# A change to a kernel

A Trainium2 kernel in raw Bass. Each change is traced through the code before it is run; then its result is given, and at the end why.

## The reference

~~~python
import numpy as np
import jax
import jax.numpy as jnp
def _softmax(x, axis=-1):
    return jax.nn.softmax(x, axis=axis)
def _gelu(x):
    return jax.nn.gelu(x, approximate=True)
def _silu(x):
    return jax.nn.silu(x)
def _sigmoid(x):
    return jax.nn.sigmoid(x)
def _layernorm(x, axis=-1, eps=1e-05):
    m = jnp.mean(x, axis=axis, keepdims=True)
    v = jnp.var(x, axis=axis, keepdims=True)
    return (x - m) / jnp.sqrt(v + eps)
def _scatter_add(tgt, idx, src, axis=0):
    return tgt.at[idx].add(src)
def _segment_sum(src, seg, n):
    return jax.ops.segment_sum(src, seg, n)
kernel_name = 'mk_gnn_ffn_d1_gnn_r8_331f6f'
def setup_inputs(seed: int=0):
    np.random.seed(seed)
    _w = jnp.asarray
    def _rec_inputs():
        import jax
        import jax.numpy as jnp
        _gk = jax.random.key(seed)
        x = -8.776e-05 + 1 * jax.random.normal(jax.random.fold_in(_gk, 1), (1250, 512), jnp.float32)
        _s = jax.random.randint(jax.random.fold_in(_gk, 2), (10000,), 0, 1250, jnp.int32)
        _d = jax.random.randint(jax.random.fold_in(_gk, 3), (10000,), 0, 1250, jnp.int32)
        _loop = jnp.arange(1250, dtype=jnp.int32)
        src = jnp.concatenate([_s, _d, _loop])
        dst = jnp.concatenate([_d, _s, _loop])
        _o = jnp.argsort(dst, stable=True)
        src = src[_o]
        dst = dst[_o]
        return (x, src, dst)
    x, src, dst = _rec_inputs()
    def _L0_gnn_setup():
        import jax, jax.numpy as jnp
        import numpy as np
        N = 1250
        D = 512
        H = 4 * D
        E = 20000
        K = 8
        DELTA = D // K
        def _gcn_conv(x, W, b, src, dst, norm, n):
            msgs = x[src] * norm[:, None]
            agg = jax.ops.segment_sum(msgs, dst, num_segments=n)
            return agg @ W + b
        key = jax.random.key(seed)
        k0, k1, k2, k3, k4, k5 = jax.random.split(key, 6)
        x_all = jax.random.normal(k0, (N, D), dtype=jnp.float32)
        edge_index = jax.random.randint(k1, (2, E), 0, N, dtype=jnp.int64)
        s1 = 1.0 / np.sqrt(D)
        s2 = 1.0 / np.sqrt(H)
        W1 = jax.random.uniform(k2, (D, H), jnp.float32, -s1, s1)
        b1 = jnp.zeros((H,), jnp.float32)
        W2 = jax.random.uniform(k3, (H, D), jnp.float32, -s2, s2)
        b2 = jnp.zeros((D,), jnp.float32)
        return {'x_all': x_all, 'max_iter': 10, 'ix': 0, 'edge_index': edge_index, 'aug_loss': 0, 'W1': W1, 'b1': b1, 'W2': W2, 'b2': b2}
    _L0_gnn_all = _L0_gnn_setup()
    _L0_gnn_in = {k: v for k, v in _L0_gnn_all.items() if k in ('W1', 'b1', 'W2', 'b2')}
    del _L0_gnn_all
    def _L0_ffn_setup():
        import jax, jax.numpy as jnp
        import numpy as np
        B, S, D = (8, 512, 512)
        E, K, M = (16, 2, 1024)
        key = jax.random.key(seed)
        ks = jax.random.split(key, 5)
        return {'x': jax.random.normal(ks[0], (B, S, D), dtype=jnp.float32), 'wg': jax.random.normal(ks[1], (D, E), dtype=jnp.float32) * D ** (-0.5), 'w0': jax.random.normal(ks[2], (E, D, M), dtype=jnp.float32) * D ** (-0.5), 'w1': jax.random.normal(ks[3], (E, D, M), dtype=jnp.float32) * D ** (-0.5), 'wo': jax.random.normal(ks[4], (E, M, D), dtype=jnp.float32) * M ** (-0.5)}
    _L0_ffn_all = _L0_ffn_setup()
    _L0_ffn_in = {k: v for k, v in _L0_ffn_all.items() if k in ('wg', 'w0', 'w1', 'wo')}
    del _L0_ffn_all
    return {'x': x, 'src': src, 'dst': dst, 'L0_gnn_W1': _L0_gnn_in['W1'], 'L0_gnn_b1': _L0_gnn_in['b1'], 'L0_gnn_W2': _L0_gnn_in['W2'], 'L0_gnn_b2': _L0_gnn_in['b2'], 'L0_ffn_wg': _L0_ffn_in['wg'], 'L0_ffn_w0': _L0_ffn_in['w0'], 'L0_ffn_w1': _L0_ffn_in['w1'], 'L0_ffn_wo': _L0_ffn_in['wo']}
def reference(x, src, dst, L0_gnn_W1, L0_gnn_b1, L0_gnn_W2, L0_gnn_b2, L0_ffn_wg, L0_ffn_w0, L0_ffn_w1, L0_ffn_wo):
    import jax
    import jax.numpy as jnp
    def _L0_gnn_ref(x_all, max_iter, ix, edge_index, aug_loss, W1, b1, W2, b2):
        import jax, jax.numpy as jnp
        import numpy as np
        N = 1250
        D = 512
        H = 4 * D
        E = 20000
        K = 8
        DELTA = D // K
        def _gcn_conv(x, W, b, src, dst, norm, n):
            msgs = x[src] * norm[:, None]
            agg = jax.ops.segment_sum(msgs, dst, num_segments=n)
            return agg @ W + b
        n = x_all.shape[0]
        loop = jnp.arange(n, dtype=edge_index.dtype)
        src = jnp.concatenate([edge_index[0], loop])
        dst = jnp.concatenate([edge_index[1], loop])
        deg = jax.ops.segment_sum(jnp.ones_like(src, dtype=x_all.dtype), dst, num_segments=n)
        dinv = jnp.where(deg > 0, jax.lax.rsqrt(deg), 0.0)
        norm = dinv[src] * dinv[dst]
        x = _gcn_conv(x_all, W1, b1, src, dst, norm, n)
        z = jax.nn.relu(x)
        z = _gcn_conv(z, W2, b2, src, dst, norm, n)
        zk = z.reshape(n, K, DELTA)
        nrm = jnp.sqrt(jnp.sum(zk * zk, axis=2, keepdims=True))
        zk = zk / jnp.maximum(nrm, 1e-12)
        return zk.reshape(n, D)
    def _L0_ffn_ref(x, wg, w0, w1, wo):
        import jax, jax.numpy as jnp
        import numpy as np
        B, S, D = (8, 512, 512)
        E, K, M = (16, 2, 1024)
        gate_logits = jnp.einsum('bsd,de->bse', x, wg)
        top_vals, top_idx = jax.lax.top_k(gate_logits, K)
        top_w = jax.nn.softmax(top_vals.astype(jnp.float32), axis=-1).astype(x.dtype)
        dense_w = jnp.sum(jax.nn.one_hot(top_idx, E, dtype=x.dtype) * top_w[..., None], axis=-2)
        out = jnp.zeros_like(x)
        for e in range(E):
            h = jax.nn.silu(x @ w0[e]) * (x @ w1[e])
            out = out + dense_w[..., e:e + 1] * (h @ wo[e])
        return out
    edge_index = jnp.stack([src, dst])
    x = x + _L0_gnn_ref(_layernorm(x, axis=-1), 10, 0, edge_index, 0, L0_gnn_W1, L0_gnn_b1, L0_gnn_W2, L0_gnn_b2)
    x = x + _L0_ffn_ref(_layernorm(x, axis=-1)[None], L0_ffn_wg, L0_ffn_w0, L0_ffn_w1, L0_ffn_wo)[0]
    return x
_drawn_inputs = setup_inputs
def setup_inputs(seed=0):
    import zlib
    import numpy as np
    out = dict(_drawn_inputs(seed))
    spreads = {'L0_gnn_b1': (0.0, 0.1), 'L0_gnn_b2': (0.0, 0.1)}
    factors = {}
    for name, (base, spread) in spreads.items():
        noise = np.random.default_rng([zlib.crc32(name.encode()), seed]).standard_normal(out[name].shape)
        drawn = base * np.exp(spread * noise) if base else spread * noise
        out[name] = jnp.asarray(drawn.astype(out[name].dtype))
    for name, factor in factors.items():
        out[name] = (out[name] * factor).astype(out[name].dtype)
    return out
~~~

## The kernel

This version passes the check below. Parts that the changes do not touch are left out, as marked.

~~~python
from contextlib import ExitStack
import concourse.bass as bass
from concourse import mybir
F32 = mybir.dt.float32
F32R = mybir.dt.float32r
F16 = mybir.dt.float16
BF16 = mybir.dt.bfloat16
I32 = mybir.dt.int32
ALU = mybir.AluOpType
ACT = mybir.ActivationFunctionType
AX_X = mybir.AxisListType.X
P = 128
GROUP = 64
LN_EPS = 1e-5
NORM_EPS = 1e-12
SLOTS = 224
SB = SLOTS - P
NO_NODE = 1300
Y_RING = 3
def gnn_moe_kernel(nc, x, src, dst, W1, b1, W2, b2, wg, w0, w1, wo, out):
    N, D = x.shape
    H = W1.shape[1]
    NE = src.shape[0]
    X, _, M = w0.shape
    NT = -(-N // P)
    NP = NT * P
    LAST = N - (NT - 1) * P
    KT, HT, MT = D // P, H // P, M // P
    G = D // GROUP
    ET = -(-NE // P)
# ... lines 31 to 33 left out
    U = 4
    EC = ET + 2 * U
    BMAX = (2 * N + X * SLOTS) // SLOTS
    NIDX = BMAX + 1
    BPE = -(-N // SLOTS)
    NCH = [(0, 512), (512, 512), (1024, NP - 1024)]
    CCH = [(0, 512), (512, 512), (1024, N - 1024)]
    ZC = 256
    NZ = NP // ZC
    HQ = 2
    HG = HT // HQ
# ... lines 45 to 51 stand in the diff
            return ctx.enter_context(nc.sbuf_tensor(name, shape, dt))
        def sem(name):
            return ctx.enter_context(nc.semaphore(name))
        ARENA = 192512
        arena = ctx.enter_context(nc.sbuf_tensor("arena", [P, ARENA], mybir.dt.uint8))
        arena_base = nc.sbuf_base - ARENA
        def at(name, offset, shape, dt=F32):
            return nc.alloc_sbuf_tensor_at(name, shape, dt, offset=arena_base + offset)
        CT = at("CT", 0, [P, NT, NP])
        CTr = at("CTr", 0, [P, NT, NP], F32R)
        erow = at("erow", 0, [P, 4, P], I32)
# ... lines 63 to 97 left out
        xt = at("xt", 51200, [P, NT, D])
        zn = at("zn", 71680, [P, 2, D])
        sq = at("sq", 75776, [P, 2, D])
        x_re = at("x_re", 79872, [P, 2, D])
        xn2 = at("xn2", 83968, [P, 2, D])
        xnT = at("xnT", 88064, [P, D])
# ... lines 104 to 109 stand in the diff
        raw = at("raw", 146432, [P, 3, KT * 512])
        xT_r = at("xT_r", 171008, [P, KT, SLOTS], F32R)
        hT_r = at("hT_r", 174592, [P, MT, SLOTS], F32R)
        hT_l = at("hT_l", 181760, [P, MT, SLOTS], F32R)
        hT_b = at("hT_b", 188928, [P, MT, SLOTS], BF16)
        sil = at("sil", 92160, [P, 2, SLOTS])
        h_f = at("h_f", 93952, [P, 2, SLOTS])
        grow = at("grow", 95744, [P, 2, D])
        ysb = at("ysb", 99840, [P, 2, D])
        xT_b = at("xT_b", 83968, [P, KT, SLOTS], BF16)
        xT_l = at("xT_l", 85760, [P, KT, SLOTS], BF16)
# ... lines 121 to 129 left out
        ones = sb("ones", [P, P])
        upper = sb("upper", [P, P])
# ... lines 132 to 134 left out
        span_c = sb("span_c", [P, 4])
        run_table = sb("run_table", [1, 3, 16], I32)
        mv = sb("mv", [P, NT, 2])
# ... lines 138 to 140 left out
        crowded = sb("crowded", [1, 2], I32)
        small = sb("small", [P, 12, NT])
        dinv = sb("dinv", [P, NT])
        scl = sb("scl", [P, NT])
        b1c = sb("b1c", [P, HT])
# ... lines 146 to 163 stand in the diff
        idx_now = sb("idx_now", [P, 2], I32)
        ps = ctx.enter_context(nc.psum_tensor("ps", [P, 8, 512], F32))
        consts = sem("consts")
        zero_set = sem("zero_set")
        y_zeroed = sem("y_zeroed")
# ... lines 169 to 176 left out
        span_ready = sem("span_ready")
# ... lines 178 to 186 left out
        rsqrt_in, rsqrt_out = sem("rsqrt_in"), sem("rsqrt_out")
# ... lines 188 to 212 left out
        y_split = sem("y_split")
# ... lines 214 to 219 left out
        gate_ps = sem("gate_ps")
        st_xn = [sem("st_xn0"), sem("st_xn1")]
        exp_in = sem("exp_in")
        exp_out = sem("exp_out")
        routes = sem("routes")
# ... lines 225 to 233 stand in the diff
        xT_done = sem("xT_done")
        ld_raw = [sem(f"ld_raw{i}") for i in range(3)]
        prep_act, prep_dve, prep_pool = sem("prep_act"), sem("prep_dve"), sem("prep_pool")
        xT_round = sem("xT_round")
        wo_used = sem("wo_used")
# ... lines 239 to 256 left out
        FIRST = [W0A, W1A, W0B, W1B]
        EACH = [WOA, WOB, W0A, W1A, W0B, W1B]
        RAW_SLOTS = 3
# ... lines 260 to 263 left out
        FREE = [
            lambda b: lambda e: e.wait_ge(wo_used, b + 1),
            lambda b: lambda e: e.wait_ge(yb_ps, b + 1),
            lambda b: lambda e: e.wait_ge(gu_ps, b * MT + MT // 2),
            lambda b: lambda e: e.wait_ge(gu_ps, b * MT + MT // 2),
# ... lines 269 to 275 stand in the diff
                    engine.value_load(run_table[0:1, 2, bass.ds(t, 1)], min_val=0, max_val=(NT - 1) * -(-ET // U)))
        def edge_column(first, i, j):
            return nc.s_assert_within(first + i * U + j, 0, EC - 2, skip_runtime_bounds_check_because="the last group ends at EC or before")
        block = ctx.enter_context(nc.Block())
        @block.sync
        def _(sp):
# ... lines 282 to 291 left out
            sp.dma_start(x_in[0:LAST, NT - 1, :], x[(NT - 1) * P:N, :]).then_inc(ld_x, 16)
            sp.dma_start(b1c[:, :], b1.rearrange("(h p) -> p h", p=P), allow_slow_non_contiguous=True).then_inc(ld_small, 16)
            sp.dma_start(b2b[:, :], b2.rearrange("(a d) -> a d", a=1).broadcast_to([P, D])).then_inc(ld_small, 16)
            sp.dma_start(wgs[:, :, :], wg.rearrange("(k p) e -> p k e", p=P)).then_inc(ld_small, 16)
            sp.wait_ge(zero_set, 1)
            sp.dma_start(y_rows[X * SLOTS:BMAX * SLOTS, :].rearrange("(p j) d -> p j d", p=SLOTS // 2),
                         zero_row[0:SLOTS // 2, :].unsqueeze(1).broadcast_to([SLOTS // 2, 2 * (BMAX - X), D])).then_inc(y_zeroed, 16)
            def load_group(g):
                sp.dma_start(raw1[:, :, :], W1[:, bass.ds(g * (HQ * P), HQ * P)].rearrange("(k p) h -> p k h", p=P)).then_inc(ld_w1, 16)
                sp.dma_start(raw2[:, :, :], W2[bass.ds(g * (HQ * P), HQ * P), :].rearrange("(h p) d -> p h d", p=P)).then_inc(ld_w2, 16)
# ... lines 302 to 310 left out
            sp.wait_ge(y_split, NT)
# ... lines 312 to 329 left out
            with sp.Fori(0, n_blocks) as b:
                own = sp.value_load(block_expert[0:1, bass.ds(b, 1)], min_val=0, max_val=X - 1)
                nxt = sp.value_load(block_expert[0:1, bass.ds(b + 1, 1)], min_val=0, max_val=X - 1)
                for i, piece in enumerate(EACH):
                    slot = (len(FIRST) + i) % RAW_SLOTS
                    before = (FIRST + EACH)[:len(FIRST) + i - RAW_SLOTS + 1]
                    if before[-1] in BY_DVE:
                        sp.wait_ge(prep_dve, b * count(EACH, BY_DVE) + count(before, BY_DVE))
                    if before[-1] in BY_POOL:
                        sp.wait_ge(prep_pool, b * count(EACH, BY_POOL) + count(before, BY_POOL) + 1)
                    sp.dma_start(raw[:, slot, :].rearrange("p (k m) -> p k m", m=512),
                                 piece[2](own if i < 2 else nxt)).then_inc(ld_raw[slot], 16)
            for t in range(NT):
                sp.wait_ge(comb, t + 1)
                n = P if t < NT - 1 else LAST
                sp.dma_start(out[t * P:t * P + n, :], xt[0:n, t, :]).then_inc(st_out, 16)
            sp.wait_ge(st_out, 16 * NT)
        @block.gpsimd
        def _(pool):
            g = nc.gpsimd
            g.memset(erow[:, :, :], NO_NODE).then_inc(edge_pad, 1)
            g.iota(iota_n[:, :], pattern=[[1, NP]], base=0, channel_multiplier=0,
                   allow_small_or_imprecise_dtypes=True).then_inc(consts, 1)
            g.memset(ident[:, :], 0.0).then_inc(consts, 1)
            g.memset(ones[:, :], 1.0).then_inc(consts, 1)
            g.memset(upper[:, :], 1.0).then_inc(consts, 1)
            g.memset(valid[:, :], 1.0).then_inc(consts, 1)
            g.memset(loops[:, :], 0.0).then_inc(consts, 1)
            g.memset(minus_half[:, :], -0.5).then_inc(consts, 1)
            pool.wait_ge(consts, 7)
            g.affine_select(out=ident[:, :], in_=ident[:, :], compare_op=ALU.not_equal, fill=1.0, base=0,
                            pattern=[[-1, P]], channel_multiplier=1).then_inc(consts, 1)
            g.affine_select(out=upper[:, :], in_=upper[:, :], compare_op=ALU.is_ge, fill=0.0, base=-1,
                            pattern=[[1, P]], channel_multiplier=-1).then_inc(consts, 1)
            g.affine_select(out=valid[:, :], in_=valid[:, :], compare_op=ALU.is_ge, fill=0.0, base=N - 1,
                            pattern=[[-P, NT]], channel_multiplier=-1).then_inc(consts, 1)
            pool.wait_ge(consts, 10)
            g.tensor_copy(ident_h, ident[:, :]).then_inc(consts, 1)
            g.memset(ecol[:, :, ET:EC], NO_NODE).then_inc(consts, 1)
            for q in range(2):
                g.iota(tlo[:, q, :], pattern=[[P, NT]], base=q * (P - 1), channel_multiplier=0,
# ... lines 371 to 408 stand in the diff
            n_blocks = pool.value_load(block_expert[0:1, 33:34], min_val=2, max_val=BMAX)
            def fetch(b):
                pool.wait_ge(g_trans, b + 1)
                g.tensor_copy(idx_now[:, 0:1], idx_all[:, 0, bass.ds(b, 1)]).then_inc(idx_ready, 1)
                g.tensor_copy(idx_now[0:SB, 1:2], idx_all[0:SB, 1, bass.ds(b, 1)]).then_inc(idx_ready, 1)
                pool.wait_ge(idx_ready, b * 2 + 2)
                hold(0)
                g.indirect_dma_start(out=grow[:, 0, :], out_offset=None, in_=xn_rows,
                                     in_offset=bass.IndirectOffsetOnAxis(ap=idx_now[:, 0:1], axis=0)).then_inc(gath_a, 16)
                g.indirect_dma_start(out=grow[0:SB, 1, :], out_offset=None, in_=xn_rows,
                                     in_offset=bass.IndirectOffsetOnAxis(ap=idx_now[0:SB, 1:2], axis=0)).then_inc(gath_b, 16)
            def rest(piece, stream, b):
                m, half, _ = piece
                pool.wait_ge(prep_act, b * len(EACH) + stream + 1)
                g.tensor_tensor(w_l[:, m, half, :], raw[:, stream % RAW_SLOTS, :],
                                w_r[:, m, half, :].bitcast(F32), ALU.subtract).then_inc(prep_pool, 1)
            fetch(0)
            rest(W1B, 3, 0)
            with pool.Fori(0, n_blocks) as b:
                fetch(b + 1)
# ... lines 429 to 434 stand in the diff
            for t in range(NT):
                n = P if t < NT - 1 else LAST
                if t >= Y_RING:
                    pool.wait_ge(comb, t - Y_RING + 1)
                for k in range(2):
                    g.indirect_dma_start(out=ygath[0:n, t % Y_RING, k, :], out_offset=None, in_=y_rows,
                                         in_offset=bass.IndirectOffsetOnAxis(ap=sloti[0:n, k, t:t + 1], axis=0)
                                         ).then_inc(ygat[t % Y_RING], 16)
        @block.scalar
        def _(act):
            s = nc.scalar
            def c_tile(t, par):
# ... lines 447 to 449 left out
                s.activation(crow[:, par, 0:N], ps[:, 3 * par:3 * par + 3, :].rearrange("p a n -> p (a n)")[:, 0:N],
                             ACT.Copy, accum_out=deg[:, bass.ds(t, 1)]).then_inc(c_row, 1)
# ... lines 452 to 560 left out
            with act.Fori(0, n_blocks) as b:
# ... lines 562 to 574 left out
                act.dma_start(y_rows[bass.ds(b * SLOTS, P), :], ysb[:, 0, :]).then_inc(st_ya, 16)
                act.dma_start(y_rows[bass.ds(b * SLOTS + P, SB), :], ysb[0:SB, 1, :]).then_inc(st_yb, 16)
        @block.vector
        def _(v):
            V = nc.vector
            steps = [0]
            def then(ins):
                steps[0] += 1
                ins.then_inc(dve, 1)
                v.wait_ge(dve, steps[0])
# ... lines 585 to 599 left out
            v.wait_ge(consts, CONSTS)
            for q in range(2):
                V.tensor_scalar(rel[:, q, :], tlo[:, 1, :], spans[:, 0, q:q + 1], None, ALU.is_ge)
                then(V.tensor_scalar(rel[:, 2 + q, :], tlo[:, 0, :], spans[:, 1, q:q + 1], None, ALU.is_le))
            V.tensor_tensor(rel[:, 0:2, :], rel[:, 0:2, :], rel[:, 2:4, :], ALU.mult).then_inc(rel_ready, 1)
# ... lines 605 to 607 left out
            v.wait_ge(rel_t, 1)
            for q in range(2):
                then(V.tensor_tensor(jval[0:NT, q, 0:ET], ps[0:NT, 1, 0:ET], jidx[0:NT, q, 0:ET], ALU.mult))
                then(V.tensor_reduce(span_c[0:NT, q:q + 1], jval[0:NT, q, 0:ET], AX_X, ALU.max))
            then(V.tensor_scalar(span_c[0:NT, 1:2], span_c[0:NT, 1:2], -1.0, 256.0, ALU.mult, ALU.add))
            then(V.tensor_scalar(span_c[0:NT, 1:2], span_c[0:NT, 1:2], float(ET - 1), None, ALU.min))
            then(V.tensor_tensor(span_c[0:NT, 2:3], span_c[0:NT, 0:1], span_c[0:NT, 1:2], ALU.subtract))
            then(V.tensor_scalar(span_c[0:NT, 2:3], span_c[0:NT, 2:3], U + 1.0, U / 2 - 0.5, ALU.max, ALU.add))
            then(V.tensor_scalar(span_c[0:NT, 3:4], span_c[0:NT, 2:3], 1.0 / U, float(1 << 23), ALU.mult, ALU.add))
            V.tensor_scalar(span_c[0:NT, 2:3], span_c[0:NT, 3:4], -float(1 << 23), None, ALU.add).then_inc(span_ready, 1)
            v.wait_ge(table_t, 1)
            V.tensor_copy(run_table[0:1, :, 0:NT], ps[0:1, 1, 0:48].rearrange("p (a n) -> p a n", a=3)[:, :, 0:NT]).then_inc(table_ready, 1)
            v.wait_ge(table_ready, 1)
            then(V.tensor_copy(dst_h[:, :], ecol[:, 1, :]))
            with v.Fori(0, NT) as t:
                first, groups, base = read_run(v, t)
                with v.Fori(0, groups) as i:
                    g = base + i
                    for j in range(0, U, 2):
                        v.wait_ge(oh_free, g * 2 + (j // 2 + 1))
                        V.tensor_tensor(oh_dst[:, bass.ds(g % 2 * (U * P) + j * P, 2 * P)].rearrange("p (j n) -> p j n", j=2),
                                        iota_n[:, bass.ds(t * P, P)].unsqueeze(1).broadcast_to([P, 2, P]),
                                        dst_h[:, bass.ds(edge_column(first, i, j), 2)].unsqueeze(2).broadcast_to([P, 2, P]),
                                        ALU.is_equal)
                        for k in (j, j + 1):
                            last = V.tensor_scalar(oh_src[:, bass.ds(g % 2 * (U * NP) + k * NP, N)], iota_n[:, 0:N],
                                                   ecol[:, 0, bass.ds(edge_column(first, i, k), 1)], None, ALU.is_equal)
                        last.then_inc(oh_ready, 1)
            v.wait_ge(ln_squared, NT)
            V.tensor_scalar(small[:, 1, :], ln_sq[:, :], 1.0 / D, LN_EPS, ALU.mult, ALU.add).then_inc(rsqrt_in, 1)
            v.wait_ge(c_row, NT + 2)
            V.tensor_reduce(most[:, 0:1], deg[:, :], AX_X, ALU.max).then_inc(crowd_in, 1)
            V.tensor_scalar(small[:, 2, :], deg[:, :], 1.0, None, ALU.max).then_inc(rsqrt_in, 1)
            v.wait_ge(rsqrt_out, 2)
            for t in range(NT):
                V.tensor_scalar(diag[:, t * P:(t + 1) * P], ident[:, :], dinv[:, t:t + 1], None,
                                ALU.mult).then_inc(diag_ready, 1)
            V.tensor_tensor(scl[:, :], dinv[:, :], small[:, 0, :], ALU.mult).then_inc(scl_ready, 1)
# ... lines 646 to 649 left out
            def make_xs(t):
                if t >= 3:
                    v.wait_ge(xs_ready, t - 2)
                V.tensor_scalar(xs_f[:, t % 3, :], x_in[:, t, :], ln_neg[:, t:t + 1], scl[:, t:t + 1], ALU.add,
                                ALU.mult).then_inc(xs_made, 1)
            def split_xs(t):
                v.wait_ge(xs_round, t + 1)
                V.tensor_tensor(xs_l[:, t, :], xs_f[:, t % 3, :], xs_r[:, t, :].bitcast(F32), ALU.subtract).then_inc(xs_ready, 1)
# ... lines 658 to 687 left out
            for lo, w in NCH:
                for m in range(KT):
                    v.wait_ge(agg_ps, n + 1)
                    V.tensor_tensor(agg_f[:, n % 2, 0:w], ps[:, n % 8, 0:w], dinv_row[:, lo:lo + w],
                                    ALU.mult).then_inc(agg_scaled, 1)
# ... lines 693 to 695 left out
                    V.tensor_tensor(agg_l[:, m, lo:lo + w], agg_f[:, n % 2, 0:w], agg_r[:, m, lo:lo + w].bitcast(F32),
                                    ALU.subtract).then_inc(agg_done, 1)
                    n += 1
            def hidden(g, c):
                for h in range(HQ):
# ... lines 701 to 704 left out
                    V.tensor_tensor(z_l[:, c % 2, h, :], z_f[:, h, :], z_r[:, c % 2, h, :].bitcast(F32),
                                    ALU.subtract).then_inc(z_done, 1)
            def add_up(g, c):
                for t in (2 * c, 2 * c + 1):
                    v.wait_ge(y_ps, g * NT + (t + 2))
                    V.tensor_tensor(yacc[:, t, :], ps[:, 4 + t % 4, :], yacc[:, t, :], ALU.add).then_inc(y_done, 1)
                    if isinstance(g, int):
                        v.wait_ge(y_round, t + 1)
                        V.scalar_tensor_tensor(y_l[:, t, :], yacc[:, t, :], dinv[:, t:t + 1], y_r[:, t, :].bitcast(F32),
                                               ALU.mult, ALU.subtract).then_inc(y_split, 1)
# ... lines 715 to 726 left out
                add_up(HG - 1, c - 1)
            add_up(HG - 1, NZ - 1)
            v.wait_ge(ld_small, 48)
            def take_z(t):
                v.wait_ge(o_ps, t + 1)
# ... lines 732 to 761 stand in the diff
            c3 = c16[:, :].rearrange("p (t e) -> p t e", e=X)
            over = lambda ap: ap.unsqueeze(2).broadcast_to([P, NT, X])
            then(V.tensor_copy(gate[:, 0, :], ps[:, 5, 0:LW]))
            for k in range(2):
                then(V.tensor_reduce(tops[:, k, :], g3(k), AX_X, ALU.max))
                then(V.tensor_tensor(g3(2), g3(k), over(tops[:, k, :]), ALU.is_equal))
                then(V.tensor_tensor(g3(3), g3(2), c3, ALU.mult))
                then(V.tensor_reduce(tops[:, 7, :], g3(3), AX_X, ALU.max))
                then(V.tensor_tensor(g3(4 + k), c3, over(tops[:, 7, :]), ALU.is_equal))
                if k == 0:
# ... lines 772 to 807 stand in the diff
            then(V.tensor_reduce(bef[0:1, 0:32], bt, AX_X, ALU.add))
            then(V.tensor_scalar(bef[0:1, 0:32], bef[0:1, 0:32], float(X - 1), None, ALU.min))
# ... lines 810 to 815 stand in the diff
                m, half, _ = piece
                lo, hi = (0, KT * 512) if part is None else (part * KT * 256, (part + 1) * KT * 256)
                if part in (None, 0):
                    v.wait_ge(ld_raw[stream % RAW_SLOTS], (b * (len(EACH) // RAW_SLOTS) + stream // RAW_SLOTS + 1) * 16)
                    free(v)
                ins = V.tensor_copy(w_b[:, m, half, lo:hi], raw[:, stream % RAW_SLOTS, lo:hi])
                if piece not in BY_POOL:
                    if part in (None, 1):
                        v.wait_ge(prep_act, b * len(EACH) + stream + 1)
                    if part is None:
                        ins = V.tensor_tensor(w_l[:, m, half, :], raw[:, stream % RAW_SLOTS, :],
                                              w_r[:, m, half, :].bitcast(F32), ALU.subtract)
# ... lines 828 to 832 left out
            def take_xT(b):
# ... lines 834 to 837 left out
                V.tensor_tensor(xT_l[:, :, P:SLOTS], ps[:, 1, 0:KT * SB].rearrange("p (k n) -> p k n", k=KT),
                                xT_r[:, :, P:SLOTS].bitcast(F32), ALU.subtract).then_inc(xT_done, 1)
# ... lines 840 to 842 left out
            with v.Fori(0, n_blocks) as b:
                for m in range(MT):
                    v.wait_ge(silu_done, b * MT + m + 1)
                    V.tensor_tensor(h_f[:, m % 2, :], ps[:, 4 + m % 2, 0:SLOTS], sil[:, m % 2, :], ALU.mult).then_inc(h_done, 1)
# ... lines 847 to 851 left out
                    V.tensor_tensor(hT_l[:, m, :], h_f[:, m % 2, :], hT_r[:, m, :].bitcast(F32), ALU.subtract).then_inc(h_split, 1)
# ... lines 853 to 866 left out
        def _(pe):
            T = nc.tensor
            pe.wait_ge(consts, CONSTS)
            pe.wait_ge(edge_rows, 1)
            for q in range(4):
                last = T.transpose(ps[:, 0, q * P:(q + 1) * P], erowf[:, q, :], ident[:, :])
# ... lines 873 to 877 left out
            for j, (c, rhs) in enumerate(((1, ident), (2, ident), (2, upper))):
                last = T.matmul(ps[0:1, 1, 16 * j:16 * j + NT], span_c[0:NT, c:c + 1], rhs[0:NT, 0:NT],
# ... lines 880 to 882 left out
            def count_edges(par, g, start):
                for j in range(U):
                    if j % 2 == 0:
                        pe.wait_ge(oh_ready, g * 2 + (j // 2 + 1))
                    for q, (lo, w) in enumerate(CCH):
                        last = T.matmul(ps[:, 3 * par + q, 0:w], oh_dst[:, bass.ds(g % 2 * (U * P) + j * P, P)],
# ... lines 889 to 892 left out
            def run_of(t):
                groups = pe.value_load(run_table[0:1, 1, bass.ds(t, 1)], min_val=2, max_val=-(-ET // U))
# ... lines 895 to 906 left out
            def turn(t, par):
                pe.wait_ge(c_row, t + 3)
                for q, n in enumerate((4, 4, 2)):
                    pe.wait_ge(ct_done, t * 3 + max(q, 1))
                    for a in range(n):
                        k = 4 * q + a
                        last = T.transpose(ps[:, 6 + q % 2, a * P:(a + 1) * P], crow[:, par, k * P:(k + 1) * P], ident[:, :])
# ... lines 914 to 927 left out
            for q, (lo, w) in enumerate(NCH):
                last = T.matmul(ps[:, 4 + q, 0:w], ones[:, :], diag[:, lo:lo + w], start=True, stop=True)
# ... lines 930 to 932 left out
            def aggregate_in(parts, counts, as_type):
                for q, (lo, w) in enumerate(NCH):
# ... lines 935 to 938 left out
                    for k in range(NT):
# ... lines 940 to 943 left out
                        for m in range(KT):
                            for part in parts:
                                last = T.matmul(ps[:, (q * KT + m) % 8, 0:w], as_type(part[:, k, m * P:(m + 1) * P]), counts[:, k, lo:lo + w],
# ... lines 947 to 953 left out
            def layer_1(g, c):
                nodes = slice(c * ZC, (c + 1) * ZC)
                for h in range(HQ):
                    cols = slice(h * P, (h + 1) * P)
                    for k in range(KT):
                        for w, a in ((W1_r, agg_r), (W1_b, agg_l), (W1_l, agg_b)):
                            last = T.matmul(ps[:, (c * HQ + h) % 4, 0:ZC], w[:, k, cols], a[:, k, nodes],
                                            start=k == 0 and w is W1_r, stop=k == KT - 1 and w is W1_l)
                    last.then_inc(z_ps, 1)
            def layer_2(g, c):
                pe.wait_ge(z_done, g * (NZ * HQ) + ((c + 1) * HQ + 2))
                for a in range(2):
                    t = 2 * c + a
                    pe.wait_ge(y_done, g * NT + max(t - 3, 0) + 1)
                    for h in range(HQ):
                        for z, w in ((z_r, W2_r), (z_l, W2_r), (z_b, W2_l)):
                            last = T.matmul(ps[:, 4 + t % 4, :], z[:, c % 2, h, a * P:(a + 1) * P], w[:, h, :],
                                            start=h == 0 and z is z_r, stop=h == HQ - 1 and z is z_b)
                    last.then_inc(y_ps, 1)
# ... lines 973 to 984 left out
            def gate_tile(t):
                pe.wait_ge(xn_done, t + 1)
                for k in range(KT):
                    last = T.transpose(ps[:, 3 + t % 2, k * P:(k + 1) * P], xn2[:, t % 2, k * P:(k + 1) * P], ident[:, :])
                last.then_inc(xnT_ps, 1)
                pe.wait_ge(xnT_done, t + 1)
                for k in range(KT):
# ... lines 992 to 1004 stand in the diff
                    last.then_inc(o_ps, 1)
                    if t >= 2:
                        gate_tile(t - 2)
            with pe.If(is_crowded == 0):
                aggregate_out((y_r, y_l), CTr, lambda part: part)
            with pe.Else():
                aggregate_out((y_r, y_l), CT, lambda part: part.bitcast(F32))
# ... lines 1012 to 1019 stand in the diff
                for k in range(KT):
                    T.transpose(ps[:, 0, k * P:(k + 1) * P], grow[:, 0, k * P:(k + 1) * P], ident[:, :])
                for k in range(KT):
                    last = T.transpose(ps[:, 1, k * SB:(k + 1) * SB], grow[0:SB, 1, k * P:(k + 1) * P], ident[0:SB, 0:SB])
                last.then_inc(g_trans, 1)
# ... lines 1025 to 1027 left out
            with pe.Fori(0, n_blocks) as b:
                pe.wait_ge(xT_done, b + 1)
                for m in range(MT):
# ... lines 1031 to 1037 left out
                    for mat, bank in ((0, 2), (1, 4)):
                        for k in range(KT):
                            cols = slice(k * HM + col, k * HM + col + P)
                            for w, a in ((w_r, xT_r), (w_b, xT_l), (w_l, xT_b)):
                                last = T.matmul(ps[:, bank + m % 2, 0:SLOTS], w[:, mat, half, cols], a[:, k, :],
                                                start=k == 0 and w is w_r, stop=k == KT - 1 and w is w_l)
                    last.then_inc(gu_ps, 1)
                turn_rows(b + 1)
                pe.wait_ge(yb_done, b * 2 + 2)
                for m in range(MT):
# ... lines 1048 to 1053 left out
                    for bank, lo, n in ((6, 0, P), (7, P, SB)):
                        for h, w in ((hT_r, w_r), (hT_l, w_r), (hT_b, w_l)):
                            last = T.matmul(ps[0:n, bank, :], h[:, m, lo:lo + n], w[:, 2, half, j * D:(j + 1) * D],
# ... lines 1057 to 1076 left out
~~~

## The check

Each version is built for the chip and then run in the instruction-level simulator with its race detector on. The run must end, and the outputs must be finite and agree with the reference within bounds. A version can fail by a data race, a semaphore race, a deadlock, NaN or inf, wrong values, a read of memory that it has not written, or a refusal by the build. The simulator fills memory that was never written with NaN and refuses most reads of bytes that still belong to an earlier tile. The race detector takes semaphore waits and drains, with what follows from them, as order. Queue order serves between TensorE's matmuls and transposes, except in the row-tile case below; on another engine it does not order a compute instruction's write after an earlier compute instruction's read, whatever the distance. It also counts as data races, when nothing orders them, two engines on one PSUM bank and 32-partition quadrant, reads included; two matmuls from different row tiles of one tiling mode into one bank and quadrant; and two Pool instructions in which different Q7 cores both read or both write the same 16 partitions, the cores being counted from each operand's start partition. A wait on an engine's compute instruction covers its earlier compute instructions. Most reads of SBUF or PSUM bytes last written under another tensor's name are refused, padding included.

## Change 1, to the kernel above

~~~diff
--- before.py
+++ after.py
@@ -45,7 +45,6 @@
     COUNT_MAX = 4095
     assert NT == 10 and KT == 4 and MT == 8 and 0 < EB <= P and NE > 3 * P
     xn_rows = nc.dram_tensor("xn_rows", [N, D], F32).ap()
-    slot_token = nc.dram_tensor("slot_token", [NIDX * SLOTS, 1], I32).ap()
     y_rows = nc.dram_tensor("y_rows", [BMAX * SLOTS, D], F32).ap()
     with ExitStack() as ctx:
         def sb(name, shape, dt=F32):
@@ -104,6 +103,9 @@
         LW = NT * X
         gate = at("gate", 71680, [P, 12, LW])
         btab = at("btab", 79360, [1, 32, X])
+        etab = at("etab", 81408, [P, X, X])
+        oh_place = at("oh_place", 90112, [P, 2 * NT, SLOTS], F16)
+        oh_block = at("oh_block", 99072, [P, 2 * NT, 32], F16)
         w_r = at("w_r", 0, [P, 3, 2, KT * 512], F32R)
         w_l = at("w_l", 105472, [P, 3, 2, KT * 512], BF16)
         w_b = at("w_b", 130048, [P, 2, 2, KT * 512], BF16)
@@ -146,18 +148,26 @@
         b1_now = sb("b1_now", [P, HQ])
         b2b = sb("b2b", [P, D])
         wgs = sb("wgs", [P, KT, X])
-        nsm = sb("nsm", [P, 8, G])
+        pow_in = sb("pow_in", [P, G + 1])
+        pow_out = sb("pow_out", [P, G + 1])
         c16 = sb("c16", [P, LW])
         valid = sb("valid", [P, NT])
-        tok = sb("tok", [P, NT], I32)
+        tok = sb("tok", [P, NT])
+        routed = sb("routed", [P, (NT + 1) * X], F16)
+        upper_h = sb("upper_h", [P, P], F16)
+        ones_h = sb("ones_h", [P, P], F16)
+        before = sb("before", [P, X, X])
+        place = sb("place", [P, SLOTS], F16)
+        rank = sb("rank", [P, 2, NT])
+        first_block = sb("first_block", [P, 2, NT])
+        part = sb("part", [P, 3, 2, NT])
         rt = sb("rt", [P, 10, X])
         slotf = sb("slotf", [P, 2, NT])
         sloti = sb("sloti", [P, 2, NT], I32)
         tops = sb("tops", [P, 8, NT])
-        bidx = sb("bidx", [1, 32])
+        bidx = sb("bidx", [P, 32])
         block_expert = sb("block_expert", [1, 34], I32)
         bef = sb("bef", [1, 34])
-        zeros_i = sb("zeros_i", [P, 64], I32)
         idx_all = sb("idx_all", [P, 2, NIDX], I32)
         credit = sb("credit", [P, 16])
         held = sb("held", [P, 2])
@@ -225,9 +235,7 @@
         rank_ps = sem("rank_ps")
         slots_ready = sem("slots_ready")
         blocks_ready = sem("blocks_ready")
-        list_zero = sem("list_zero")
-        list_done = sem("list_done")
-        idx_loaded = sem("idx_loaded")
+        place_ready, slots_ps, rows_known = sem("place_ready"), sem("slots_ps"), sem("rows_known")
         idx_ready = sem("idx_ready")
         gath_a, gath_b = sem("gath_a"), sem("gath_b")
         g_trans = sem("g_trans")
@@ -269,7 +277,7 @@
             lambda b: lambda e: e.wait_ge(gu_ps, b * MT + MT),
             lambda b: lambda e: e.wait_ge(gu_ps, b * MT + MT),
         ]
-        CONSTS = 20
+        CONSTS = 18
         def read_run(engine, t):
             return (engine.value_load(run_table[0:1, 0, bass.ds(t, 1)], min_val=0, max_val=ET - 1),
                     engine.value_load(run_table[0:1, 1, bass.ds(t, 1)], min_val=2, max_val=-(-ET // U)),
@@ -371,38 +379,36 @@
                        allow_small_or_imprecise_dtypes=True).then_inc(consts, 1)
                 g.iota(jidx[:, q, :], pattern=[[1 - 2 * q, 256]], base=1 if q == 0 else 256, channel_multiplier=0,
                        allow_small_or_imprecise_dtypes=True).then_inc(consts, 1)
-            g.iota(tok[:, :], pattern=[[P, NT]], base=0, channel_multiplier=1).then_inc(consts, 1)
             g.iota(c16[:, :], pattern=[[0, NT], [-1, X]], base=X, channel_multiplier=0,
                    allow_small_or_imprecise_dtypes=True).then_inc(consts, 1)
             g.iota(bidx[:, :], pattern=[[1, 32]], base=0, channel_multiplier=0,
                    allow_small_or_imprecise_dtypes=True).then_inc(consts, 1)
-            g.memset(zeros_i[:, :], 0).then_inc(consts, 1)
             pool.wait_ge(consts, CONSTS)
             def rsqrt(n, where, value, width):
                 pool.wait_ge(rsqrt_in, n)
                 g.tensor_tensor(where, value, minus_half[:, 0:width], ALU.pow).then_inc(rsqrt_out, 1)
+            g.iota(tok[:, :], pattern=[[P, NT]], base=0, channel_multiplier=1,
+                   allow_small_or_imprecise_dtypes=True).then_inc(consts, 1)
+            g.iota(place[:, :], pattern=[[1, SLOTS]], base=0, channel_multiplier=0,
+                   allow_small_or_imprecise_dtypes=True).then_inc(consts, 1)
+            g.memset(before[:, :, :], 1.0).then_inc(consts, 1)
+            g.memset(routed[:, :], 0.0).then_inc(consts, 1)
+            g.tensor_copy(upper_h[:, :], upper[:, :]).then_inc(consts, 1)
+            g.tensor_copy(ones_h[:, :], ones[:, :]).then_inc(consts, 1)
+            pool.wait_ge(consts, CONSTS + 6)
+            g.tensor_tensor(tok[:, :], tok[:, :], valid[:, :], ALU.mult).then_inc(consts, 1)
+            g.affine_select(out=before[:, :, :], in_=before[:, :, :], compare_op=ALU.is_ge, fill=0.0, base=-1,
+                            pattern=[[1, X], [-1, X]], channel_multiplier=0).then_inc(consts, 1)
             rsqrt(1, small[:, 0, :], small[:, 1, :], NT)
             rsqrt(2, dinv[:, :], small[:, 2, :], NT)
             pool.wait_ge(agg_ps, KT * len(NCH))
             g.memset(yacc[:, :, :], 0.0).then_inc(yacc_zero, 1)
             for t in range(NT):
-                rsqrt(2 * t + 3, nsm[:, 2, :], nsm[:, 1, :], G)
-                rsqrt(2 * t + 4, small[:, 8, t:t + 1], small[:, 3, t:t + 1], 1)
+                rsqrt(t + 3, pow_out[:, :], pow_in[:, :], G + 1)
+            rsqrt(NT + 3, pow_out[:, G:G + 1], pow_in[:, G:G + 1], 1)
             def hold(c):
                 g.tensor_tensor(held[:, c:c + 1], ones[:, 0:1], ones[:, 0:1], ALU.mult)
-            g.dma_start(slot_token.rearrange("(p j) a -> p (j a)", p=SLOTS // 2), zeros_i[0:SLOTS // 2, 0:2 * NIDX]).then_inc(list_zero, 16)
-            pool.wait_ge(list_zero, 16)
             pool.wait_ge(slots_ready, 1)
-            for t in range(NT):
-                n = P if t < NT - 1 else LAST
-                for k in range(2):
-                    g.indirect_dma_start(out=slot_token, out_offset=bass.IndirectOffsetOnAxis(ap=sloti[0:n, k, t:t + 1], axis=0),
-                                         in_=tok[0:n, t:t + 1], in_offset=None).then_inc(list_done, 16)
-            pool.wait_ge(list_done, 16 * 2 * NT)
-            by_slot = slot_token.rearrange("(b s) a -> s (b a)", s=SLOTS)
-            g.dma_start(idx_all[:, 0, :], by_slot[0:P, :], allow_slow_non_contiguous=True).then_inc(idx_loaded, 16)
-            g.dma_start(idx_all[0:SB, 1, :], by_slot[P:SLOTS, :], allow_slow_non_contiguous=True).then_inc(idx_loaded, 16)
-            pool.wait_ge(idx_loaded, 32)
             pool.wait_ge(st_xn[0], 16 * (NT // 2))
             pool.wait_ge(st_xn[1], 16 * (NT // 2))
             pool.wait_ge(blocks_ready, 1)
@@ -429,6 +435,7 @@
                 for i, piece in enumerate(EACH):
                     if piece in BY_POOL:
                         rest(piece, len(FIRST) + i, b)
+            pool.wait_ge(rows_known, 1)
             pool.wait_ge(st_ya, n_blocks * 16 + 16)
             pool.wait_ge(st_yb, n_blocks * 16 + 16)
             hold(1)
@@ -732,30 +739,32 @@
                 V.scalar_tensor_tensor(zn[:, t % 2, :], ps[:, t % 3, :], dinv[:, t:t + 1], b2b[:, :], ALU.mult,
                                        ALU.add).then_inc(o_read, 1)
             def make_xn(t):
-                v.wait_ge(rsqrt_out, 2 * t + 4)
+                v.wait_ge(rsqrt_out, t + 4)
                 if t >= 2:
                     v.wait_ge(st_xn[t % 2], 16 * (t // 2))
                     v.wait_ge(xnT_ps, t - 1)
-                V.tensor_scalar(xn2[:, t % 2, :], xt[:, t, :], mv[:, t, 0:1], small[:, 8, t:t + 1], ALU.subtract,
+                V.tensor_scalar(xn2[:, t % 2, :], xt[:, t, :], mv[:, t, 0:1], pow_out[:, G:G + 1], ALU.subtract,
                                 ALU.mult).then_inc(xn_done, 1)
+            V.memset(pow_in[:, G:G + 1], 1.0)
             take_z(0)
             for t in range(NT):
                 z = zn[:, t % 2, :]
                 groups = z.rearrange("p (g f) -> p g f", g=G)
                 v.wait_ge(sq_out, t + 1)
-                then(V.tensor_reduce(nsm[:, 0, :], sq[:, t % 2, :].rearrange("p (g f) -> p g f", g=G), AX_X, ALU.add))
-                V.tensor_scalar(nsm[:, 1, :], nsm[:, 0, :], NORM_EPS ** 2, None, ALU.max).then_inc(rsqrt_in, 1)
+                then(V.tensor_reduce(pow_in[:, 0:G], sq[:, t % 2, :].rearrange("p (g f) -> p g f", g=G), AX_X, ALU.add))
+                V.tensor_scalar(pow_in[:, 0:G], pow_in[:, 0:G], NORM_EPS ** 2, None, ALU.max).then_inc(rsqrt_in, 1)
+                if t + 1 < NT:
+                    take_z(t + 1)
+                v.wait_ge(rsqrt_out, t + 3)
                 if t >= 1:
                     make_xn(t - 1)
-                if t + 1 < NT:
-                    take_z(t + 1)
-                v.wait_ge(rsqrt_out, 2 * t + 3)
-                then(V.tensor_tensor(groups, groups, nsm[:, 2, :].unsqueeze(2).broadcast_to([P, G, GROUP]), ALU.mult))
+                then(V.tensor_tensor(groups, groups, pow_out[:, 0:G].unsqueeze(2).broadcast_to([P, G, GROUP]), ALU.mult))
                 v.wait_ge(ld_xre[t % 2], 16 * (t // 2 + 1))
                 then(V.tensor_tensor(xt[:, t, :], x_re[:, t % 2, :], z, ALU.add))
                 then(V.bn_stats(st6[:, t, :], xt[:, t, :]))
                 then(V.bn_aggr(mv[:, t, :], st6[:, t, :]))
-                V.tensor_scalar(small[:, 3, t:t + 1], mv[:, t, 1:2], LN_EPS, None, ALU.add).then_inc(rsqrt_in, 1)
+                last = V.tensor_scalar(pow_in[:, G:G + 1], mv[:, t, 1:2], LN_EPS, None, ALU.add)
+            last.then_inc(rsqrt_in, 1)
             make_xn(NT - 1)
             v.wait_ge(gate_ps, NT)
             g3 = lambda j: gate[:, j, :].rearrange("p (t e) -> p t e", e=X)
@@ -772,36 +781,40 @@
                     then(V.scalar_tensor_tensor(gate[:, 1, :], gate[:, 4, :], -3.0e38, gate[:, 0, :], ALU.mult, ALU.add))
             V.tensor_tensor(tops[:, 2, :], tops[:, 1, :], tops[:, 0, :], ALU.subtract).then_inc(exp_in, 1)
             then(V.tensor_tensor(gate[:, 6, :], gate[:, 4, :], gate[:, 5, :], ALU.add))
-            V.tensor_tensor(g3(7), g3(6), over(valid[:, :]), ALU.mult).then_inc(routes, 1)
+            V.tensor_tensor(routed[:, 0:LW].rearrange("p (t e) -> p t e", e=X), g3(6), over(valid[:, :]), ALU.mult).then_inc(routes, 1)
             v.wait_ge(exp_out, 1)
             then(V.tensor_scalar(tops[:, 4, :], tops[:, 3, :], 1.0, None, ALU.add))
             then(V.reciprocal(tops[:, 5, :], tops[:, 4, :]))
             then(V.tensor_tensor(tops[:, 6, :], tops[:, 5, :], tops[:, 3, :], ALU.mult))
+            twice = lambda ap: ap.unsqueeze(1).broadcast_to([P, 2, LW])
+            chosen = gate[:, 4:6, :]
+            g4 = lambda ap: ap.rearrange("p k (t e) -> p k t e", e=X)
             v.wait_ge(rank_ps, 1)
-            then(V.tensor_copy(gate[:, 8, :], ps[:, 7, 0:LW]))
-            then(V.memset(rt[:, 0, :], 0.0))
-            for t in range(NT):
-                then(V.tensor_tensor(gate[:, 9, t * X:(t + 1) * X], ps[:, 6, t * X:(t + 1) * X], rt[:, t % 2, :], ALU.add))
-                then(V.tensor_tensor(rt[:, (t + 1) % 2, :], ps[:, 7, t * X:(t + 1) * X], rt[:, t % 2, :], ALU.add))
-            tot = rt[:, NT % 2, :]
-            then(V.memset(rt[:, 2, :], 1.0))
-            for m in range(1, BPE):
-                then(V.tensor_scalar(rt[:, 3, :], tot, float(m * SLOTS), None, ALU.is_gt))
-                then(V.tensor_tensor(rt[:, 2, :], rt[:, 2, :], rt[:, 3, :], ALU.add))
-            cur, nxt, sh = 4, 5, 1
-            then(V.tensor_copy(rt[:, cur, :], rt[:, 2, :]))
-            while sh < X:
-                V.tensor_copy(rt[:, nxt, 0:sh], rt[:, cur, 0:sh])
-                then(V.tensor_tensor(rt[:, nxt, sh:X], rt[:, cur, sh:X], rt[:, cur, 0:X - sh], ALU.add))
-                cur, nxt, sh = nxt, cur, 2 * sh
-            ends = rt[:, cur, :]
-            then(V.tensor_tensor(rt[:, 6, :], ends, rt[:, 2, :], ALU.subtract))
-            then(V.tensor_scalar(rt[:, 7, :], rt[:, 6, :], float(SLOTS), None, ALU.mult))
-            then(V.tensor_tensor(g3(10), g3(9), rt[:, 7, :].unsqueeze(1).broadcast_to([P, NT, X]), ALU.add))
-            for k in range(2):
-                then(V.tensor_tensor(g3(11), g3(10), g3(4 + k), ALU.mult))
-                then(V.tensor_reduce(slotf[:, k, :], g3(11), AX_X, ALU.add))
-            V.tensor_copy(sloti[:, :, :], slotf[:, :, :]).then_inc(slots_ready, 1)
+            then(V.tensor_copy(rt[:, 0, :], ps[:, 6, LW:LW + X]))
+            then(V.tensor_tensor(gate[:, 7:9, :], chosen, twice(ps[:, 6, 0:LW]), ALU.mult))
+            then(V.tensor_reduce(rank[:, :, :], g4(gate[:, 7:9, :]), AX_X, ALU.add))
+            def rounded(out, value, tmp):
+                then(V.tensor_scalar(tmp, value, float(1 << 23), None, ALU.add))
+                then(V.tensor_scalar(out, tmp, -float(1 << 23), None, ALU.add))
+            then(V.tensor_scalar(rt[:, 1, :], rt[:, 0, :], 1.0 / SLOTS, 0.5 - 0.5 / SLOTS, ALU.mult, ALU.add))
+            rounded(rt[:, 2, :], rt[:, 1, :], rt[:, 3, :])
+            then(V.tensor_scalar(rt[:, 2, :], rt[:, 2, :], 1.0, None, ALU.max))
+            then(V.tensor_tensor(etab[:, :, :], before[:, :, :], rt[:, 2, :].unsqueeze(1).broadcast_to([P, X, X]), ALU.mult))
+            then(V.tensor_reduce(rt[:, 4, :], etab[:, :, :], AX_X, ALU.add))
+            then(V.tensor_tensor(g4(gate[:, 7:9, :]), g4(chosen), rt[:, 4, :].unsqueeze(1).unsqueeze(1).broadcast_to([P, 2, NT, X]), ALU.mult))
+            then(V.tensor_reduce(first_block[:, :, :], g4(gate[:, 7:9, :]), AX_X, ALU.add))
+            then(V.tensor_scalar(part[:, 0, :, :], rank[:, :, :], 1.0 / SLOTS, 0.5 / SLOTS - 0.5, ALU.mult, ALU.add))
+            rounded(part[:, 0, :, :], part[:, 0, :, :], part[:, 1, :, :])
+            then(V.tensor_tensor(part[:, 1, :, :], first_block[:, :, :], part[:, 0, :, :], ALU.add))
+            then(V.scalar_tensor_tensor(part[:, 2, :, :], part[:, 0, :, :], -float(SLOTS), rank[:, :, :], ALU.mult, ALU.add))
+            for t in range(NT):
+                for k in range(2):
+                    j = 2 * t + k
+                    V.tensor_scalar(oh_place[:, j, :], place[:, :], part[:, 2, k, t:t + 1], None, ALU.is_equal)
+                    V.tensor_scalar(oh_block[:, j, :], bidx[:, :], part[:, 1, k, t:t + 1], tok[:, t:t + 1], ALU.is_equal,
+                                    ALU.mult).then_inc(place_ready, 1)
+            then(V.tensor_tensor(rt[:, 5, :], rt[:, 4, :], rt[:, 2, :], ALU.add))
+            ends = rt[:, 5, :]
             bt = btab[:, :, :]
             then(V.tensor_tensor(bt, bidx[0:1, :].unsqueeze(2).broadcast_to([1, 32, X]),
                                  ends[0:1, :].unsqueeze(1).broadcast_to([1, 32, X]), ALU.is_ge))
@@ -810,6 +823,11 @@
             then(V.tensor_copy(bef[0:1, 32:33], ends[0:1, X - 1:X]))
             then(V.tensor_copy(bef[0:1, 33:34], ends[0:1, X - 1:X]))
             V.tensor_copy(block_expert[0:1, :], bef[0:1, :]).then_inc(blocks_ready, 1)
+            v.wait_ge(slots_ps, 1)
+            V.tensor_copy(idx_all[:, 0, :], ps[:, 7, 0:NIDX])
+            V.tensor_copy(idx_all[0:SB, 1, :], ps[0:SB, 1, 0:NIDX]).then_inc(slots_ready, 1)
+            then(V.scalar_tensor_tensor(slotf[:, :, :], first_block[:, :, :], float(SLOTS), rank[:, :, :], ALU.mult, ALU.add))
+            V.tensor_copy(sloti[:, :, :], slotf[:, :, :]).then_inc(rows_known, 1)
             v.wait_ge(blocks_ready, 1)
             n_blocks = v.value_load(block_expert[0:1, 33:34], min_val=2, max_val=BMAX)
             def rest_piece(piece, stream, b, free, part=None):
@@ -992,13 +1010,14 @@
                     last = T.matmul(ps[:, 5, t * X:(t + 1) * X], xnT[:, k * P:(k + 1) * P], wgs[:, k, :],
                                     start=k == 0, stop=k == KT - 1)
                 last.then_inc(gate_ps, 1)
-            pe.wait_ge(y_split, NT)
             pe.wait_ge(ld_small, 48)
             def aggregate_out(parts, counts, as_type):
                 for t in range(NT):
                     if t >= 3:
                         pe.wait_ge(o_read, t - 2)
                     for k in range(NT):
+                        if t == 0:
+                            pe.wait_ge(y_split, k + 1)
                         for part in parts:
                             last = T.matmul(ps[:, t % 3, :], counts[:, k, t * P:(t + 1) * P], as_type(part[:, k, :]),
                                             start=k == 0 and part is parts[0], stop=k == NT - 1 and part is parts[-1])
@@ -1012,8 +1031,17 @@
             gate_tile(NT - 2)
             gate_tile(NT - 1)
             pe.wait_ge(routes, 1)
-            T.matmul(ps[:, 6, 0:LW], upper[:, :], gate[:, 7, :], start=True, stop=True)
-            T.matmul(ps[:, 7, 0:LW], ones[:, :], gate[:, 7, :], start=True, stop=True).then_inc(rank_ps, 1)
+            T.matmul(ps[:, 6, 0:LW + X], upper_h[:, :], routed[:, :], start=True, stop=False)
+            for t in range(NT):
+                last = T.matmul(ps[:, 6, (t + 1) * X:(NT + 1) * X].rearrange("p (t e) -> p t e", e=X), ones_h[:, :],
+                                routed[:, t * X:(t + 1) * X].unsqueeze(1).broadcast_to([P, NT - t, X]),
+                                start=False, stop=t == NT - 1)
+            last.then_inc(rank_ps, 1)
+            for j in range(2 * NT):
+                pe.wait_ge(place_ready, j + 1)
+                T.matmul(ps[:, 7, 0:32], oh_place[:, j, 0:P], oh_block[:, j, :], start=j == 0, stop=j == 2 * NT - 1)
+                last = T.matmul(ps[0:SB, 1, 0:32], oh_place[:, j, P:SLOTS], oh_block[:, j, :], start=j == 0, stop=j == 2 * NT - 1)
+            last.then_inc(slots_ps, 1)
             def turn_rows(b):
                 pe.wait_ge(gath_a, b * 16 + 16)
                 pe.wait_ge(gath_b, b * 16 + 16)
~~~

### Trace

1. Hunks in order.
- `slot_token` in DRAM goes.
- `etab` at 81408, `oh_place` at 90112 and `oh_block` at 99072 are new in the arena.
- `nsm` and `zeros_i` go. `pow_in`, `pow_out`, `routed`, `upper_h`, `ones_h`, `before`, `place`, `rank`, `first_block` and `part` come. `tok` becomes F32, `bidx` gets 128 partitions.
- Semaphores `list_zero`, `list_done`, `idx_loaded` go; `place_ready`, `slots_ps`, `rows_known` come. `CONSTS` is 18.
- Pool: eight set-up instructions after `CONSTS`, merged powers, no scatter or reload of the slot list, a wait on `rows_known`.
- DVE: `make_xn` after `take_z(t + 1)`; closed-form ranks and blocks; one-hots; index copies from banks 7 and 1.
- PE: `y_split` per k; rank matmuls into bank 6; 40 one-hot matmuls into banks 7 and 1.

2. Is 18 the right constant? Seven memsets, three selects, `ident_h`, the `ecol` memset, four iotas, `c16` and `bidx` make 18. Pool waits for 18 before the extra increments, so none of them can meet a wait for 18. The extras before the next wait are two iotas, two memsets and two copies, which is `CONSTS + 6`. Closed.

3. Who orders `tok`, `place`, `before`, `upper_h`, `ones_h` for DVE and PE, which wait only for 18? Pool issues them before `rsqrt(1, ...)`, DVE waits `rsqrt_out`, and by the check such a wait covers Pool's earlier instructions. PE comes through `routes`. The last X columns of `routed` come from its memset. Closed.

4. Arena bytes. `gate` ends at 71680+7680=79360, `btab` at 81408, `etab` at 82432. That lies in `x_re`, whose last read is inside `then(...)`. `oh_place` takes 20·224·2=8960, to 99072; `oh_block` takes 1280, to 100352. Both overlie `sil`, `h_f`, `grow` and `ysb`. The first write to `grow` is `fetch(0)`, after `slots_ready`, which follows `slots_ps`, the last PE read. Other arena names in these bytes stand in left-out lines. Growth outside the arena is about 2.3 KB; the total cannot be formed.

5. Power merge. `rsqrt_in` runs 1, 2, then 3 to 12 in the loop, then 13 from `last`; Pool waits t+3 and finally NT+3=13. At t=0 column G holds the memset 1.0. At t=5, `rsqrt(8)` reads the variance of tile 4, and `make_xn(4)` waits `rsqrt_out` 8. Pool overwrites `pow_out` only after the next `rsqrt_in`, which DVE issues after its reads. Width G+1=9 is below the NT=10 already taken from `minus_half`. Closed.

6. Can the moved `take_z(t + 1)` deadlock? It needs `o_ps` t+2. PE reaches that after `gate_tile(t-2)`, needing `xn_done` t-1, given by `make_xn(t-2)` one iteration earlier. ACT's order around `xnT_done` is left out, so its share is not judged.

7. Early start of `aggregate_out`. Tile 0 waits `y_split` k+1, which follows `y_r` through `y_round` and `y_l` directly. It writes bank 0 while DVE reads banks 4 to 7. The last `layer_2` already waited `z_done` for every hidden tile, so bank 0 has been drained of z. Closed.

8. Rank matmuls. The first covers columns 0:176 of bank 6 with `start=True`. Trip t=0 adds tile 0's counts to tiles 1 to 10, t=5 to tiles 6 to 10, t=9 to the total column only. All bits were set by the first, so later ones accumulate, as the Trainium skill's PSUM page states. The F16 values are 0 and 1. `upper` keeps n-p-1 ≥ 0, so ranks are exclusive and each expert's first token has rank 0. Closed.

9. Blocks per expert: `1.0 / SLOTS, 0.5 - 0.5 / SLOTS`. Total 224 gives 1.4978, rounded to 1; total 225 gives 1.5022, rounded to 2. Values are at least 0.4978, so adding 2^23 stays at or above 2^23, where fp32 spacing is 1. `before[e1, e2]` is 1 for e2 < e1, so `rt[:, 4, :]` holds the first blocks. Closed.

10. Block within an expert: `part[:, 0, :, :], rank[:, :, :], 1.0 / SLOTS, 0.5 / SLOTS - 0.5`, then `rounded`. Rank 224 gives 0.5022, rounded to 1; rank 223 gives 0.4978, rounded to 0. Rank 0 gives 0.00223-0.5 = -0.49777. Does the 2^23 addition round that to 0? The sum is 8388607.50223, below 2^23, where fp32 spacing is 0.5. The neighbours are 8388607.5 and 8388608.0, and the nearer is 8388607.5. Subtracting 2^23 leaves -0.5, not 0.

11. How many ranks does that reach? A negative value below -0.25 goes to -0.5. That is (r+0.5)/224 < 0.25, so r = 0 to 55. Rank 55 gives -0.25223, hence -0.5; rank 56 gives -0.24777, hence 0. VectorE computes in fp32 by the Trainium skill's VectorE page, and the intermediate is stored in the F32 `part[:, 1]`, so nothing restores it.

12. Following rank 0 of an expert with first block 3: `part[:, 1]` is 2.5 and `part[:, 2]` is 0.5·224+0=112. `oh_place` marks place 112, but `oh_block` compares the integers of `bidx` with 2.5, so its row is all zero. The matmuls add nothing, and slot 3·224+0 keeps index 0. Rank 55 goes the same way with place 167.

13. Does the return path hide this? `slotf` is `first_block * SLOTS + rank`, without `part`, so the token fetches row 3·224+0. That row was made from token 0's `xn_rows`. The token therefore receives token 0's expert output. Up to 56 ranks for each of 16 experts, near 900 of 2500 routings, are affected, all finite.

14. The rest of the one-hot path: `tok` up to 1249 is exact in F16, pad rows give 0, and both pointer scalars are F32. Bank 1's group has M=96, bank 7's has M=128, in separate banks. `slots_ready` follows both copies, and PE writes bank 1 again only after the gathers. `rows_known` precedes the `sloti` gathers. Closed.

15. Ranking: the half-step rounding in step 10 occurs on every schedule and input with used experts. No earlier race, hang or refusal follows from printed lines; the open points are ACT's order, hidden arena names and the total of step 4. The forecast is finite but wrong outputs for tokens of rank 0 to 55.

Verdict before the run: it gives wrong values (chance of passing: 4 in 100).

### Result

The version gave wrong values.

~~~text
output 0 (1250, 512): relative error 3.309e-01 (under 2e-2 is asked for); farthest at (261, 391): 0.10025370121002197 for 2.872483730316162
~~~

## Trying a fix

Step 10 found it: `rounded` leaves -0.5 for ranks 0 to 55, so tokens fetch wrong rows. That fits a finite 3.309e-01, farthest at (261, 391). A repair must round small negatives to integers; changing the constant inside `rounded` serves both callers.

~~~diff
--- before.py
+++ after.py
@@ -795,6 +795,6 @@
             then(V.tensor_reduce(rank[:, :, :], g4(gate[:, 7:9, :]), AX_X, ALU.add))
             def rounded(out, value, tmp):
-                then(V.tensor_scalar(tmp, value, float(1 << 23), None, ALU.add))
-                then(V.tensor_scalar(out, tmp, -float(1 << 23), None, ALU.add))
+                then(V.tensor_scalar(tmp, value, float(3 << 22), None, ALU.add))
+                then(V.tensor_scalar(out, tmp, -float(3 << 22), None, ALU.add))
             then(V.tensor_scalar(rt[:, 1, :], rt[:, 0, :], 1.0 / SLOTS, 0.5 - 0.5 / SLOTS, ALU.mult, ALU.add))
             rounded(rt[:, 2, :], rt[:, 1, :], rt[:, 3, :])
~~~

Around 3·2^22 = 12582912 the fp32 spacing is 1 on both sides, so -0.49777 becomes 0 and ranks 223 and 224 still give 0 and 1. The block counts of 224 and 225 stay 1 and 2. No instruction, wait or byte is added. The remaining risk is a second wrong value that the first one hid; the run already ended without a race or a hang. Chance of passing: 93 in 100.

The patched version passed the check.

The pass confirms that rounding around `float(3 << 22)` cures the fault, though the patched version was not run on a chip. It adds no order and gives up no overlap and no part of the change. The block count goes through the same helper but did not need it. In the cause, "so tokens fetch wrong rows" is false: `slotf` names the right row, and that row holds token 0's output.

## Why change 1 failed

Adding and subtracting a constant is sure to round a value to its nearest integer only where the fp32 spacing at the sum is 1, so the sum must lie between 2^23 and 2^24. With 2^23 itself that asks for a value of zero or more; a small negative value comes out right only where it lies within 0.25 of an integer, as from rank 56 on. The rule is fp32 arithmetic on the code's constants, and the Trainium skill's VectorE page states fp32 compute, so a chip would be harmed too.

Before the change, the printed lines used 2^23 only for `span_c`, whose value there is at least (5 + 1.5)/4, and formed the slots without `part`.

The trace in hindsight. The forecast of wrong values was right. Steps 10 to 13 decided it, and they hold. Recounted, 16 experts times 56 ranks is 896, within 2500 routings; token 0's own routings among them come out right, since index 0 is theirs. Step 9 holds: its smallest value is about 0.4978, so that sum never falls below 2^23. Step 2 has a false detail: the first seven increments of `consts` come from the `iota_n` iota and six memsets, not from seven memsets; its total of 18 stands. Step 4's "Both overlie" holds only for the two tensors taken together: `oh_place` ends at 99072, before `ysb` at 99840, and `oh_block` lies over the end of `grow` and the start of `ysb` alone. Steps 4 and 6 left open the hidden arena names, the total outside the arena and ACT's order; the patched version passed, which settles them for this check. No second fault showed.

To carry over. When a change reuses the add-and-subtract 2^23 rounding on a new value, check its sign: for a value below zero the sum falls below 2^23, where the fp32 spacing is 0.5 and half-integers survive, so try the smallest input, here rank 0.
